# A change to a kernel

A Trainium2 kernel in Tile. Each change is traced through the code before it is run; then its result is given, and at the end why.

## The inputs

From the reference program:

~~~python
kernel_name = 'mk_adaln_d2_jaxref_r8_c41b63'
~~~

The reference program's inputs, by name, type and shape:

~~~text
L0_attn_x: float32 [8, 512, 128]
L0_attn_Wq: float32 [128, 128]
L0_attn_bq: float32 [128]
L0_attn_Aq: float32 [8, 128]
L0_attn_Bq: float32 [128, 8]
L0_attn_Wk: float32 [128, 128]
L0_attn_bk: float32 [128]
L0_attn_Ak: float32 [8, 128]
L0_attn_Bk: float32 [128, 8]
L0_attn_Wv: float32 [128, 128]
L0_attn_bv: float32 [128]
L0_attn_Av: float32 [8, 128]
L0_attn_Bv: float32 [128, 8]
L0_attn_Wo: float32 [128, 128]
L0_attn_bo: float32 [128]
L0_attn_Ao: float32 [8, 128]
L0_attn_Bo: float32 [128, 8]
L0_ffn_w_router: float32 [8, 128]
L0_ffn_W1: float32 [8, 512, 128]
L0_ffn_b1: float32 [8, 512]
L0_ffn_W2: float32 [8, 128, 512]
L0_ffn_b2: float32 [8, 128]
L0_ffn_Ws1: float32 [512, 128]
L0_ffn_bs1: float32 [512]
L0_ffn_Ws2: float32 [128, 512]
L0_ffn_bs2: float32 [128]
L0_c: float32 [8, 128]
L0_wmod: float32 [128, 768]
L1_attn_conv_w: float32 [128, 1, 4]
L1_attn_conv_b: float32 [128]
L1_attn_Win: float32 [128, 80]
L1_attn_b_in: float32 [80]
L1_attn_Wout: float32 [16, 128]
L1_attn_b_out: float32 [128]
L1_attn_A_log: float32 [16]
L1_ffn_dw_kernel: float32 [128, 1, 3]
L1_ffn_dw_bias: float32 [128]
L1_ffn_pw_w: float32 [128, 128]
L1_ffn_pw_b: float32 [128]
L1_ffn_router_w: float32 [8, 128]
L1_ffn_router_b: float32 [8]
L1_ffn_expert_w: float32 [8, 128, 128]
L1_ffn_expert_b: float32 [8, 128]
L1_ffn_out_w: float32 [128, 128]
L1_ffn_out_b: float32 [128]
L1_ffn_norm_w: float32 [128]
L1_ffn_ff_down_w: float32 [32, 128]
L1_ffn_ff_down_b: float32 [32]
L1_ffn_ff_up_w: float32 [128, 32]
L1_ffn_ff_up_b: float32 [128]
L1_c: float32 [8, 128]
L1_wmod: float32 [128, 768]
~~~

## The kernel

This version passes the check below. Parts that the changes do not touch are left out, as marked.

~~~python
import math
from contextlib import ExitStack
import concourse.bass as bass
import concourse.tile as tile
from concourse import mybir
from concourse.masks import make_identity
from concourse._compat import with_exitstack
from concourse.bass import IndirectOffsetOnAxis
FP = mybir.dt.float32
I32 = mybir.dt.int32
U32 = mybir.dt.uint32
AF = mybir.ActivationFunctionType
ALU = mybir.AluOpType
AX = mybir.AxisListType
PSUM = bass.MemoryType.PSUM
B, S, D = 8, 512, 128
P = 128
NC4 = S // P
NT = B * NC4
NE, NF = 8, 4
HD = 8
QSCALE = 1.0 / math.sqrt(HD)
LORA_SCALE = 2.0
MOE_SCALE = 1.0 / math.sqrt(1.0 + 2.0 / 8.0)
A_EPS = 1e-4
BLK = 256
PB = (6, 2)
PC = tuple(n * NC4 for n in PB)
CAP = tuple(n * S for n in PB)
NBLK = tuple(2 * n * S // BLK + NE - 1 for n in PB)
def home(b):
    return (0, b) if b < PB[0] else (1, b - PB[0])
COLS = {}
# ... lines 34 to 41 left out
NCOLS = _n
class InOrder:
    def __init__(self, engine, pin):
        self.engine, self.pin = engine, pin
    def __getattr__(self, name):
        call = getattr(self.engine, name)
        return lambda *args, **kwargs: self.pin(call(*args, **kwargs))
# ... lines 49 to 69 left out
):
    nc = tc.nc
    pin = tc.keep_in_program_order
    V, A, G, Q = (InOrder(e, pin) for e in (nc.vector, nc.scalar, nc.gpsimd, nc.sync))
    T = nc.tensor
    const = ctx.enter_context(tc.tile_pool(name="const", bufs=1))
    stat = ctx.enter_context(tc.tile_pool(name="stat", bufs=4))
    def ct(shape, name):
        return const.tile(shape, FP, tag=name, name=name)
# ... lines 79 to 81 left out
    def load_x(b):
        Q.dma_start(out=xs[b], in_=x_in[b].rearrange("(c p) d -> p c d", p=P))
# ... lines 84 to 111 left out
    def col(name, i=0, n=1):
        a = COLS[name][0] + i
        return pc[:, a : a + n]
# ... lines 115 to 120 left out
    before = ct([P, P], "before")
# ... lines 122 to 152 left out
    def new_stats(name):
        return ct([P, NT, 2], f"mv_{name}"), ct([P, NT], f"rstd_{name}")
    def stats(xap, mv, b):
        for c in range(NC4):
            st = stat.tile([P, 6], FP, tag="bnst", name="bnst")
            V.bn_stats(st, xap[:, c, :])
            V.bn_aggr(mv[:, b * NC4 + c, :], st)
    def modulate(dst, pt, mod, ks, kc, b):
        A.activation(
            dst,
            pt.rearrange("p c t -> p (c t)"),
            AF.Identity,
            bias=mod[:, ks, b : b + 1],
            scale=mod[:, kc, b : b + 1],
        )
    def folded(out, src):
# ... lines 169 to 172 left out
        while n > 1:
            n //= 2
            if n > 1:
                dst = stat.tile([P, NC4 * NE * n], FP, tag=f"fold{n}", name=f"fold{n}", bufs=1)[:, 0 : flat_n * n]
# ... lines 177 to 182 left out
    def ranks(p, pool, on):
# ... lines 184 to 186 left out
        gt = pool.tile(shape, FP, tag="rk_gt", name="rk_gt", bufs=1)
        eq = pool.tile(shape, FP, tag="rk_eq", name="rk_eq", bufs=1)
# ... lines 189 to 192 left out
        rk = pool.tile([P, NC4, NE], FP, tag="rk", name="rk")
# ... lines 194 to 198 left out
    def bc8(t):
        return t.unsqueeze(2).to_broadcast([P, NC4, NE])
    def root_begin(r, var, eps, scale=None, on=None):
        on = on or V
        v = stat.tile([P, NC4], FP, tag="var4", name="var4", bufs=8)
        if scale is None:
            on.tensor_scalar(v, var, eps, None, ALU.add)
        else:
            on.tensor_scalar(v, var, scale, eps, ALU.mult, ALU.add)
        G.tensor_tensor(r, v, mhalf, ALU.pow)
        return v
    def root_end(r, v, on=None):
        on = on or V
        if on is V:
            q = stat.tile([P, NC4], FP, tag="var4", name="q4", bufs=8)
            V.tensor_tensor(q, r, r, ALU.mult)
            V.scalar_tensor_tensor(q, q, -0.5, v, ALU.mult, ALU.mult)
            V.scalar_tensor_tensor(r, q, 1.5, r, ALU.add, ALU.mult)
        else:
            on.tensor_tensor(v, v, r, ALU.mult)
            on.tensor_tensor(v, v, r, ALU.mult)
            on.tensor_scalar(v, v, -0.5, 1.5, ALU.mult, ALU.add)
            on.tensor_tensor(r, r, v, ALU.mult)
    dram = ctx.enter_context(tc.tile_pool(name="rows", bufs=1, space=bass.MemoryType.DRAM))
    x_rows = [dram.tile([NE * CAP[h], D], FP, tag=f"x_rows{h}", name=f"x_rows{h}") for h in range(2)]
    y_rows = [dram.tile([NBLK[h] * BLK, D], FP, tag=f"y_rows{h}", name=f"y_rows{h}") for h in range(2)]
    g_rows = [dram.tile([NE, S], FP, tag=f"g_rows{b}", name=f"g_rows{b}") for b in range(B)]
    m_rows = [dram.tile([B, D], FP, tag=f"m_rows{k}", name=f"m_rows{k}") for k in range(9)]
    h_chan = [dram.tile([P, S], FP, tag=f"h_chan{b}", name=f"h_chan{b}") for b in range(B)]
    mv1, rs1 = new_stats("l0a")
    mv2, rs2 = new_stats("l0f")
    LEAD = 6
    STEPS = 4 * 4 * B
    ES = 28
    kp = ctx.enter_context(tc.tile_pool(name="kp", bufs=1, side="right"))
    route_cm = tc.tile_pool(name="fr", bufs=2, side="right")
    fr = route_cm.__enter__()
    with tc.tile_pool(name="at", bufs=2) as at, tc.tile_pool(name="sc", bufs=4, space=PSUM) as psc, tc.tile_pool(
        name="mx", bufs=2, space=PSUM
    ) as pmx:
        ate_cm = tc.tile_pool(name="ate", bufs=1)
        ate = ate_cm.__enter__()
        vaugs = []
        for i in range(2):
            va = ate.tile([P, NC4, 16, 32], FP, tag=f"vaug{i}", name=f"vaug{i}")
# ... lines 244 to 246 left out
        def pair(name):
            return pmx.tile([P, 2, S], FP, tag="mx", name=name)
        def bank(name):
            return psc.tile([P, NC4, P], FP, tag="sc", name=name)
        def flat(ps):
            return ps.rearrange("p c t -> p (c t)")
        def early(shape, name):
            return ate.tile([shape[0], S], FP, tag="es", name=name, bufs=ES)[:, 0 : shape[1]]
        wq_sb = early([P, S], "wq_sb")
        A.dma_start(out=wq_sb, in_=wqkvo.rearrange("p n d -> p (n d)"))
# ... lines 257 to 272 left out
        def silu_c():
            A.activation(sc_t, col("c0", 0, 16), AF.Silu)
# ... lines 275 to 289 left out
        def clamp(mod, scale):
            for k in (2, 5):
                g = mod[:, k, :]
                mag = stat.tile([P, B], FP, tag="mag", name="mag")
                V.scalar_tensor_tensor(mag, g, -1.0, g, ALU.mult, ALU.max)
                V.tensor_scalar(mag, mag, 0.25, None, ALU.max)
                V.tensor_scalar(g, g, 0.0, 2.0, ALU.is_ge, ALU.mult)
                V.scalar_tensor_tensor(g, g, -1.0, mag, ALU.add, ALU.mult)
            if scale is not None:
                V.tensor_scalar(mod[:, 5, :], mod[:, 5, :], scale, None, ALU.mult)
        def low_rank():
            pl = bank("plr")
            for n in range(4):
                q = slice(n * D, (n + 1) * D)
                pin(T.matmul(pl[:, n, :], lhsT=lora_sb[0][:, q], rhs=lora_sb[1][:, q], start=True, stop=True))
            V.scalar_tensor_tensor(
                wqk.rearrange("p n d -> p (n d)"), flat(pl), LORA_SCALE, wq_sb, ALU.mult, ALU.add
            )
            V.tensor_scalar(bqs, col("bq"), QSCALE, None, ALU.mult)
        gab = ct([P, B], "gab")
        def out_bias():
            pe = bank("pe0")
            pin(T.matmul(pe[:, 0, 0:1], lhsT=wqk[:, 3, :], rhs=col("bv"), start=True, stop=True))
            V.tensor_add(boe, pe[:, 0, 0:1], col("bo"))
            V.tensor_scalar(gab, mod0[:, 2, :], boe, None, ALU.mult)
        def mod_rows(src, n):
            pg = bank("prow")
            pin(T.matmul(pg[0:B, 0, :], lhsT=src, rhs=ident, start=True, stop=True))
            row = early([B, D], "mrow")
            A.copy(row, pg[0:B, 0, :])
            Q.dma_start(out=m_rows[n], in_=row)
        def mod_rows_in(dst, n):
            Q.dma_start(out=dst, in_=m_rows[n].partition_broadcast(P))
        batch, group, es_of, part_of = {}, {}, {}, {}
        def load_stats(b, c):
            st = stat.tile([P, 6], FP, tag="bnst", name="bnst")
            V.bn_stats(st, xs[b][:, c, :])
            V.bn_aggr(mv1[:, b * NC4 + c, :], st)
        def load_root(b, step=None):
            r = rs1[:, b * NC4 : (b + 1) * NC4]
            if step != 1:
                batch["root"] = root_begin(r, mv1[:, b * NC4 : (b + 1) * NC4, 1], 1e-5, on=V if b == 0 else G)
            if step != 0:
                root_end(r, batch.pop("root"), on=V if b == 0 else G)
        def keep_busy(n):
            ps = bank("idle")
            for _ in range(n):
                pin(T.matmul(ps[:, 0, :], lhsT=ident, rhs=ident, start=True, stop=True))
        def load_batch(b, step):
            if step == 0:
                xh = ate.tile([P, NC4, D], FP, tag="xh", name="xh")
# ... lines 341 to 348 left out
            else:
# ... lines 350 to 353 left out
                ht = ate.tile([P, S], FP, tag="ht", name="ht")
                modulate(ht, pt, mod0, 0, 1, b)
                batch[b]["ht"] = ht
        def project_batch(b, step):
            d = batch[b]
            if step == 0:
                d["ps"] = ps = pair("pqk")
                for n in range(2):
                    pin(T.matmul(ps[:, n, :], lhsT=wqk[:, n, :], rhs=d["ht"], start=True, stop=True))
                d["q"] = ate.tile([P, S], FP, tag="qf", name="qf", bufs=2)
                A.activation(d["q"], ps[:, 0, :], AF.Identity, bias=bqs, scale=QSCALE)
            else:
                d["k"] = ate.tile([P, S], FP, tag="kf", name="kf", bufs=2)
                A.activation(d["k"], d.pop("ps")[:, 1, :], AF.Identity, bias=col("bk"))
# ... lines 368 to 380 left out
        def split(g):
            b, m = g // 4, g % 4
            sp = (m + 1) % 4
            qt = ate.tile([P, S], FP, tag="qt", name="qt", bufs=3)
            kt = ate.tile([P, S], FP, tag="kt", name="kt", bufs=3)
            (V if g == 0 else G).tensor_scalar(qt, batch[b]["q"], mask[:, m : m + 1], zero, ALU.mult, ALU.add)
            G.tensor_scalar(kt, batch[b]["k"], mask[:, m : m + 1], spare[:, sp : sp + 1], ALU.mult, ALU.add)
            group[g] = (qt, kt)
# ... lines 389 to 423 left out
        def max_done(g):
            qt, _ = group[g]
            pt = bank("pmt")
            for c in range(NC4):
                pin(T.transpose(pt[:, c, :], mpads[g % 4][:, c, :], ident))
            V.scalar_tensor_tensor(qt, flat(pt), -1.0, qt, ALU.mult, ALU.add)
# ... lines 430 to 444 left out
        def exps(t, found):
            for j, ps in found:
                es = ate.tile([P, S], FP, tag="es", name="es", bufs=ES)
                A.activation(es, ps, AF.Exp)
                es_of[t, j] = es
        def weigh(g, qc):
# ... lines 451 to 464 left out
            if qc == 0:
                part_of[g] = at.tile([P, NC4, P], FP, tag="part", name="part")
            A.copy(part_of[g][:, qc, :], ps[:, 0, :])
        def normalise(g):
# ... lines 469 to 473 left out
            if m == 0:
                batch[b]["o"] = at.tile([P, NC4, D], FP, tag="o", name="o", bufs=1)
            p4 = pt.rearrange("p c (j r) -> p c j r", r=32)
            rd = stat.tile([P, NC4, 4], FP, tag="rd", name="rd")
# ... lines 478 to 480 left out
        def channels_back(b):
            o = batch[b]["o"]
            pt = bank("pot")
            for c in range(NC4):
                pin(T.transpose(pt[:, c, :], o[:, c, :], ident))
            ot = at.tile([P, S], FP, tag="ot", name="ot", bufs=1)
            A.copy(ot, flat(pt))
            wo = at.tile([P, D], FP, tag="wo", name="wo")
            G.tensor_tensor(wo, wqk[:, 3, :], ga_rows[:, b, :], ALU.mult)
            batch[b]["ot"], batch[b]["wo"] = ot, wo
        def out_proj(b):
            d = batch.pop(b)
            py = bank("py")
            for c in range(NC4):
                pin(T.matmul(py[:, c, :], lhsT=d["ot"][:, c * P : (c + 1) * P], rhs=d["wo"], start=True, stop=True))
            V.tensor_add(xs[b], xs[b], py)
        def out_stats(b, c):
            st = stat.tile([P, 6], FP, tag="bnst", name="bnst")
            V.bn_stats(st, xs[b][:, c, :])
            V.bn_aggr(mv2[:, b * NC4 + c, :], st)
        after = {}
        def at_slot(s, do):
            after.setdefault(s, []).append(do)
        for g in range(4 * B):
# ... lines 505 to 540 left out
        for h in range(2):
            def kept(shape, name, kind=FP):
                return kp.tile(shape, kind, tag=f"{name}{h}", name=f"{name}{h}")
# ... lines 544 to 560 left out
        def tokens(b, step):
            toks = half[home(b)[0]]["tok"]
            if step == 0:
                r4, m4 = rs2[:, b * NC4 : (b + 1) * NC4], mv2[:, b * NC4 : (b + 1) * NC4, :]
                root_end(r4, root_begin(r4, m4[:, :, 1], 1e-5, on=G), on=G)
                nm = chosen["nm"] = stat.tile([P, NC4], FP, tag="nm", name="nm")
                G.tensor_tensor(nm, m4[:, :, 0], r4, ALU.mult)
                G.tensor_scalar(nm, nm, -1.0, None, ALU.mult)
            elif step <= NC4:
                if step == 1:
                    toks[b] = fr.tile([P, NC4, D], FP, tag="tok", name="tok", bufs=3)
# ... lines 572 to 583 left out
        def turn(b):
            tok = half[home(b)[0]]["tok"][b]
            pt = bank("ptf")
            for c in range(NC4):
                pin(T.transpose(pt[:, c, :], tok[:, c, :], ident))
            hf = fr.tile([P, S], FP, tag="hf", name="hf", bufs=1)
            A.copy(hf, flat(pt))
            Q.dma_start(out=h_chan[b], in_=hf)
            half[home(b)[0]]["hf"] = hf
        def route(b):
            h, j = home(b)
            hh, i4 = half[h], slice(NC4 * j, NC4 * j + NC4)
            pl = bank("pl")
            for c in range(NC4):
                pin(
                    T.matmul(
                        pl[:, c, 0:NE], lhsT=hh["hf"][:, c * P : (c + 1) * P], rhs=wrout_sb[:, 0, :], start=True, stop=True
                    )
                )
            A.copy(hh["probs"][:, i4, :], pl[:, :, 0:NE])
        def choose(b, step):
# ... lines 605 to 607 left out
            if step == 0:
                mx = stat.tile([P, NC4], FP, tag="mx4", name="mx4")
# ... lines 610 to 613 left out
            elif step == 2:
                sm = stat.tile([P, NC4], FP, tag="sm4", name="sm4")
# ... lines 616 to 620 left out
            else:
                rk = chosen.pop("rk")
                sel = chosen[b] = fr.tile([P, NC4, NE], FP, tag="sel", name="sel")
# ... lines 624 to 628 left out
                tmp = fr.tile([P, 2, NC4, NE], FP, tag="tmp", name="tmp")
                G.tensor_tensor(tmp, which, pr.unsqueeze(1).to_broadcast([P, 2, NC4, NE]), ALU.mult)
                folded(hh["gates"][:, :, i4], tmp)
        def place(b, step):
            h, j = home(b)
            hh, i4 = half[h], slice(NC4 * j, NC4 * j + NC4)
            if step == 0:
# ... lines 636 to 640 left out
                cnt = fr.tile([P, 2, NC4 * NE], FP, tag="cnt", name="cnt")
                A.copy(cnt, ps[:, 0:2, 0 : NC4 * NE])
                chosen["cnt"] = cnt
            elif step == 1:
# ... lines 645 to 647 left out
                inc = chosen["inc"] = fr.tile([P, NE, NC4], FP, tag="inc", name="inc")
# ... lines 649 to 651 left out
            else:
                inc = chosen.pop("inc")
                tmp = fr.tile([P, 2, NC4, NE], FP, tag="tmp", name="tmp")
# ... lines 655 to 657 left out
                ux = chosen["ux", b] = fr.tile([P, 2, NC4], U32, tag="ux", name="ux")
                G.tensor_copy(ux, hh["xrows"][:, :, i4])
        def scatter(b, n):
            h, _ = home(b)
            c, k = n // 2, n % 2
            pin(
                nc.gpsimd.indirect_dma_start(
                    out=x_rows[h],
                    out_offset=IndirectOffsetOnAxis(ap=chosen["ux", b][:, k, c : c + 1], axis=0),
                    in_=half[h]["tok"][b][:, c, :],
                    in_offset=None,
                )
            )
        TABLE = 3 + NF
        blocks = {}
        def table(h, step):
            hh, n, j = half[h], NBLK[h], CAP[h] // BLK
            shape = [P, n, NE]
            def tt(m, name):
                return fr.tile([P, NBLK[0] * NE], FP, tag=name, name=name, bufs=1)[:, 0:m]
            if step == 0:
                own = stat.tile([P, NE], FP, tag="own", name="own")
                V.scalar_tensor_tensor(own, count[:, 0:NE], -float(CAP[h]), hh["next"], ALU.mult, ALU.add)
                cmp = tt(NE * j, "cmp").rearrange("p (e j) -> p e j", j=j)
                steps = stat.tile([P, CAP[0] // BLK], FP, tag="steps", name="steps")[:, 0:j]
# ... lines 683 to 689 left out
                ends = stat.tile([P, NE], FP, tag="ends", name="ends")
# ... lines 691 to 693 left out
                ahead = stat.tile([P, NE], FP, tag="ahead", name="ahead")
# ... lines 695 to 710 left out
                V.tensor_copy(hh["of"], of)
# ... lines 712 to 728 left out
        def rows_back(h):
            hh = half[h]
            shape = [P, 2, PC[h], NE]
            tmp = fr.tile([P, 2 * PC[0] * NE], FP, tag="tmph", name="tmph", bufs=1)[:, 0 : 2 * PC[h] * NE]
            tmp = tmp.rearrange("p (k c e) -> p k c e", k=2, e=NE)
            V.tensor_tensor(
                tmp, hh["which"], hh["shift"].unsqueeze(1).unsqueeze(1).to_broadcast(shape), ALU.mult
            )
            yr = stat.tile([P, 2, PC[0]], FP, tag="yr", name="yr", bufs=1)[:, :, 0 : PC[h]]
            V.tensor_reduce(yr, tmp, AX.X, ALU.add)
            V.tensor_tensor(hh["yrows"], yr, hh["xrows"], ALU.add)
        def fill(h, i, n):
            wide = x_rows[h].rearrange("(p r) d -> p (r d)", p=P).rearrange("p (k s) -> p k s", s=P)
            Q.dma_start(out=wide[:, i : i + n, :], in_=zeros.unsqueeze(1).to_broadcast([P, n, P]))
# ... lines 743 to 755 left out
        def slot(s):
            t, half_ = s // 2, s % 2
            u = t + LEAD
            if t < 0 <= u and half_ == 0:
                maxima_first(u)
            found = scores(t, half_) if 0 <= t < STEPS else []
            reduce = maxima(u, 1 - half_) if 0 <= t and u < STEPS else None
            exps(t, found)
            if reduce is not None:
                reduce()
            for do in after.get(s, []):
                do()
        mv3, rs3 = new_stats("l1a")
        mv4, rs4 = new_stats("l1f")
        events = {}
        def when(t, do, *args):
            events.setdefault(t, []).append(lambda: do(*args))
        def lt(shape, name, tag=None, bufs=1):
            return lw.tile(shape, FP, tag=tag or name, name=name, bufs=bufs)
        def b4(b):
            return slice(NC4 * b, NC4 * b + NC4)
        shared, turned = {}, {}
        def routed(h, i):
            def locate(it):
                it["e"], it["r"] = (
                    nc.values_load(
                        half[h][name][0:1, i : i + 1],
                        engines=[mybir.EngineType.SP],
                        min_val=0,
                        max_val=most,
                        skip_runtime_bounds_check_because="held to the last one by a minimum",
                    )
                    for name, most in (("of", NE - 1), ("row0", NE * CAP[h] - BLK))
                )
            def fetch(it):
                if "r" not in it:
                    locate(it)
                it["xg"] = fr.tile([P, 2, D], FP, tag="xg", name="xg", bufs=4)
                Q.dma_start(out=it["xg"], in_=x_rows[h][bass.ds(it["r"], BLK), :].rearrange("(c p) d -> p c d", p=P))
            def fetch_1(it):
                it["w1"] = fr.tile([P, NF * P], FP, tag="w1b", name="w1b", bufs=3)
                Q.dma_start(out=it["w1"], in_=w1t[:, bass.ds(it["e"], 1), :].rearrange("p o f -> p (o f)"))
            def fetch_2(it):
                it["w2"] = fr.tile([P, NF, D], FP, tag="w2b", name="w2b", bufs=3)
                Q.dma_start(
                    out=it["w2"].rearrange("p f d -> p (f d)"),
                    in_=w2t[:, bass.ds(it["e"], 1), :, :].rearrange("p o f d -> p (o f d)"),
                )
            def turn_in(it):
                ps = bank("pxt")
                for c in range(2):
                    pin(T.transpose(ps[:, c, :], it["xg"][:, c, :], ident))
                it["x"] = fw.tile([P, BLK], FP, tag="xt", name="xt", bufs=3)
                V.tensor_copy(it["x"], flat(ps)[:, 0:BLK])
            def leave(it, py):
                yb = fw.tile([P, 2, D], FP, tag="yb", name="yb", bufs=3)
                A.copy(yb, py[:, 0:2, :])
                Q.dma_start(
                    out=y_rows[h][BLK * i : BLK * (i + 1), :].rearrange("(c p) d -> p c d", p=P), in_=yb
                )
# ... lines 816 to 825 left out
        def everyone(b, i):
            h, j = home(b)
            hh = half[h]
            def fetch(it):
                if i == 0:
                    turned[b] = fw.tile([P, S], FP, tag="hl", name="hl", bufs=3)
                    Q.dma_start(out=turned[b], in_=h_chan[b])
                it["w1"], it["w2"] = ws1, ws2
                it["x"] = turned[b][:, BLK * i : BLK * (i + 1)]
            def turn_in(it):
                pg = bank("pgt")
                c0 = NC4 * j + 2 * i
                for c in range(2):
                    pin(T.transpose(pg[0 : NE + 1, c, :], hh["gate"][:, c0 + c, :], ident))
                it["gt"] = fw.tile([NE + 1, BLK], FP, tag="gt", name="gt", bufs=4)
                V.tensor_copy(it["gt"], flat(pg)[0 : NE + 1, 0:BLK])
            def first(it, py):
                for c in range(2):
                    pin(
                        T.matmul(
                            py[:, c, :],
                            lhsT=it["gt"][:, c * P : (c + 1) * P],
                            rhs=b2_sb,
                            start=(c == 0),
                            stop=False,
                            skip_group_check=True,
                        )
                    )
            def leave(it, py):
                if i == 0:
                    shared[b] = lt([P, NC4, D], "sh", bufs=B)
                A.copy(shared[b][:, 2 * i : 2 * i + 2, :], py[:, 0:2, :])
# ... lines 858 to 868 left out
        def up(it):
            ph = pair("ph").rearrange("p a (b t) -> p (a b) t", t=BLK)
            for f in range(NF):
                pin(T.matmul(ph[:, f, :], lhsT=it["w1"][:, f * P : (f + 1) * P], rhs=it["x"], start=True, stop=True))
            it["hid"] = fw.tile([P, NF, BLK], FP, tag="hid", name="hid")
            for f in range(NF):
                A.activation(it["hid"][:, f, :], ph[:, f, :], AF.Gelu_apprx_tanh, bias=it["bias"](f))
# ... lines 876 to 891 left out
        gathered = {}
        def gather(b, n):
            c, k = n // 2, n % 2
            h, j = home(b)
# ... lines 896 to 923 left out
        def two_stats(b, mv, i):
            for c in (2 * i, 2 * i + 1):
                st = stat.tile([P, 6], FP, tag="bnst", name="bnst")
                V.bn_stats(st, xs[b][:, c, :])
                V.bn_aggr(mv[:, b * NC4 + c, :], st)
        k1 = {}
        def rows_out(src, n):
            pg = bank("prow")
            pin(T.matmul(pg[0:B, 0, :], lhsT=src, rhs=ident, start=True, stop=True))
            row = lt([P, S], "mrow", tag="gt1", bufs=2)[0:B, 0:D]
            A.copy(row, pg[0:B, 0, :])
            Q.dma_start(out=m_rows[n], in_=row)
        def rows_in(dst, n):
            for k, d in enumerate(dst):
                w = B // len(dst)
                Q.dma_start(out=d, in_=m_rows[n][w * k : w * k + w, :].partition_broadcast(P))
        def scaled_rows(k, c, n):
            g = stat.tile([P, B], FP, tag="mag", name="gcol")
            V.tensor_scalar(g, mod1[:, k, :], col(c), None, ALU.mult)
            rows_out(g, n)
# ... lines 944 to 987 left out
        def pointwise():
            pwk = k1["pwk"] = lt([P, 3, D], "pwk")
            for t in range(3):
                V.tensor_scalar(pwk[:, t, :], l1w_sb[:, 0, :], col("dw_k", t), None, ALU.mult)
            pp = flat(bank("ppb"))
            pin(T.matmul(pp[:, 0:1], lhsT=l1w_sb[:, 0, :], rhs=col("dw_bias"), start=True, stop=True))
            pwb = k1["pwb"] = lt([P, 1], "pwb")
            V.tensor_add(pwb, pp[:, 0:1], col("pw_b"))
            pwb2 = k1["pwb2"] = lt([P, 1], "pwb2")
            V.tensor_scalar(pwb2, pwb, 0.5, None, ALU.mult)
        held = {}
        def centre(b, mv, rs, v):
            r = rs[:, b4(b)]
            root_end(r, v)
            nm = stat.tile([P, NC4], FP, tag="nm", name="nm")
            V.scalar_tensor_tensor(nm, mv[:, b4(b), 0], -1.0, r, ALU.mult, ALU.mult)
            xh = lt([P, NC4, D], "xh", bufs=2)
            for c in range(NC4):
                A.activation(
                    xh[:, c, :], xs[b][:, c, :], AF.Identity, bias=nm[:, c : c + 1], scale=r[:, c : c + 1]
                )
            return xh
        def channels(b, xh, ks, kc, lead, tail):
            hq = lt([P, S + 2], "hq", bufs=3)
            if lead:
                G.memset(hq[:, 0:lead], 0.0)
            if tail:
                G.memset(hq[:, lead + S : lead + S + tail], 0.0)
            pt = bank("ptn")
            for c in range(NC4):
                pin(T.transpose(pt[:, c, :], xh[:, c, :], ident))
            modulate(hq[:, lead : lead + S], pt, mod1, ks, kc, b)
            return hq
        GROUPS = ((0, 1, 2, 3), (4, 5), (6, 7))
        def place_in_group(b):
            h = next(h for h, g in enumerate(GROUPS) if b in g)
            j = GROUPS[h].index(b)
            return h, slice(32 * (j // 2), 32 * (j // 2) + 32), j % 2
        def ssm_root(b):
            held["v3", b] = root_begin(rs3[:, b4(b)], mv3[:, b4(b), 1], 1e-5)
        def ssm_centre(b):
            held["xh", b] = centre(b, mv3, rs3, held.pop(("v3", b)))
        def ssm_bias(b):
            G.tensor_tensor(xs[b], xs[b], gab_rows[:, b : b + 1, :].to_broadcast([P, NC4, D]), ALU.add)
        def ssm_channels(b):
            held["hp", b] = channels(b, held.pop(("xh", b)), 0, 1, 1, 1)
        def ssm_conv(b, step):
            hp, n = held["hp", b], S - 1
            if step == 0:
                xc = held["xc", b] = lt([P, S], "xc", bufs=2)
                G.memset(xc[:, n:S], 0.0)
                V.tensor_scalar(xc[:, 0:n], hp[:, 0:n], col("conv_w", 0), col("conv_b"), ALU.mult, ALU.add)
            xc = held["xc", b]
            for k in (2 * step, 2 * step + 1):
                if k > 0:
                    V.scalar_tensor_tensor(
                        xc[:, 0:n], hp[:, k : k + n], col("conv_w", k), xc[:, 0:n], ALU.mult, ALU.add
                    )
            if step == 1:
                held.pop(("hp", b))
        def ssm_project(h, s):
            if s == 0:
                for name in ("dl", "bi", "ci"):
                    held[name] = lt([P, S], name)[0 : 16 * len(GROUPS[h]), :]
            ps = flat(bank("pj"))
            for i in range(2):
                xc = held.pop(("xc", GROUPS[h][2 * s + i]))
                for k in range(3):
                    pin(
                        T.matmul(
                            ps[32 * k : 32 * k + 32, :],
                            lhsT=k1["wip"][:, k, i, :],
                            rhs=xc,
                            start=(i == 0),
                            stop=(i == 1),
                        )
                    )
            for k, name in enumerate(("dl", "bi", "ci")):
                A.copy(held[name][32 * s : 32 * s + 32, :], ps[32 * k : 32 * k + 32, :])
        def chained(h, name, tag=None):
            held[name] = lt([P, S], name, tag=tag)[0 : 16 * len(GROUPS[h]), :]
            return held[name]
        def of_states(h, name, i=0):
            return k1[name][0 : 16 * len(GROUPS[h]), i : i + 1]
        def chain_1(h, step):
            dl = held["dl"]
            if step == 0:
                V.tensor_scalar(dl, dl, of_states(h, "bias"), None, ALU.add)
                u = chained(h, "u")
                V.scalar_tensor_tensor(u, dl, -1.0, dl, ALU.mult, ALU.min)
            else:
                u = held["u"]
                A.activation(u, u, AF.Exp)
                A.activation(u, u, AF.Ln, bias=ones[0 : 16 * len(GROUPS[h]), 0:1])
        def chain_2(h, step):
            dl, u = held["dl"], held["u"]
            if step == 0:
                V.scalar_tensor_tensor(dl, dl, 0.0, u, ALU.max, ALU.add)
                da = chained(h, "da")
                G.tensor_scalar(da, dl, of_states(h, "asm"), None, ALU.mult)
                ts = chained(h, "ts")
                G.tensor_scalar(ts, da, 1.0 / 6.0, 0.5, ALU.mult, ALU.add)
                G.tensor_tensor(ts, ts, da, ALU.mult)
                G.tensor_scalar(ts, ts, 1.0, of_states(h, "small"), ALU.add, ALU.mult)
            else:
                A.activation(chained(h, "ab"), dl, AF.Exp, scale=of_states(h, "an"))
        def chain_3(h, step):
            if step == 0:
                bs = chained(h, "bs", "da")
                V.tensor_scalar(bs, held["ab"], -1.0, of_states(h, "inva"), ALU.add, ALU.mult)
            else:
                bs = held["bs"]
                V.tensor_add(bs, bs, held["ts"])
                V.scalar_tensor_tensor(bs, held["bi"], of_states(h, "bias", 1), bs, ALU.add, ALU.mult)
        def chain_4(h):
            hh, ci = held["u"], held["ci"]
            V.tensor_tensor_scan(hh, held["ab"], held["bs"], 0.0, ALU.mult, ALU.add)
            V.scalar_tensor_tensor(ci, ci, of_states(h, "bias", 2), hh, ALU.add, ALU.mult)
        def out_weights(h):
            for b in GROUPS[h]:
                _, r, i = place_in_group(b)
                wo = held["wo", b] = lt([P, D], "wo1", bufs=4)
                G.tensor_tensor(wo[r, :], k1["wop"][r, i, :], ga_rows[r, b, :], ALU.mult)
        def ssm_out(b):
            _, r, _ = place_in_group(b)
            wo = held.pop(("wo", b))
            py = bank("py1")
            for c in range(NC4):
                pin(
                    T.matmul(
                        py[:, c, :], lhsT=held["ci"][r, c * P : (c + 1) * P], rhs=wo[r, :], start=True, stop=True
                    )
                )
            V.tensor_add(xs[b], xs[b], py)
        x1s, ffn = {}, {}
        def ffn_root(b):
            held["v4", b] = root_begin(rs4[:, b4(b)], mv4[:, b4(b), 1], 1e-5)
        def ffn_centre(b):
            held["xh", b] = centre(b, mv4, rs4, held.pop(("v4", b)))
        def ffn_bias(b):
            G.tensor_tensor(xs[b], xs[b], cb_rows[:, b : b + 1, :].to_broadcast([P, NC4, D]), ALU.add)
        def ffn_channels(b):
            held["hq", b] = channels(b, held.pop(("xh", b)), 3, 4, 2, 0)
        def ffn_pointwise(b):
            hq = held.pop(("hq", b))
            pw = flat(bank("pw"))
            for t in range(3):
                pin(T.matmul(pw, lhsT=k1["pwk"][:, t, :], rhs=hq[:, t : t + S], start=(t == 0), stop=(t == 2)))
            x1 = flat(lt([P, NC4, D], "x1", tag="sh", bufs=B))
            sl = lt([P, S], "sl", tag="xc", bufs=2)
            if b in GROUPS[0]:
                th = lt([P, S], "th", tag="gt1", bufs=2)
                A.activation(th, pw, AF.Tanh, bias=k1["pwb2"], scale=0.5)
                V.tensor_scalar(sl, pw, k1["pwb"], 0.5, ALU.add, ALU.mult)
                V.scalar_tensor_tensor(sl, th, 1.0, sl, ALU.add, ALU.mult)
            else:
                A.activation(sl, pw, AF.Silu, bias=k1["pwb"])
            G.tensor_tensor(x1, hq[:, 2 : S + 2], sl, ALU.add)
            x1s[b] = x1
        def ffn_logits(b):
            x1 = x1s[b]
            pl = bank("pl1")
            for c in range(NC4):
                pin(
                    T.matmul(
                        pl[:, c, 0:NE], lhsT=x1[:, c * P : (c + 1) * P], rhs=wrout_sb[:, 1, :], start=True, stop=True
                    )
                )
            lg = stat.tile([P, NC4, NE], FP, tag="prob", name="lg")
            V.tensor_tensor(lg, pl[:, :, 0:NE], rb_sb.unsqueeze(1).to_broadcast([P, NC4, NE]), ALU.add)
            ffn[b] = {"lg": lg}
        def ffn_ranks(b):
            lg = ffn[b]["lg"]
            shape = [P, NC4, NE, NE]
            pj, pe = lg.unsqueeze(2).to_broadcast(shape), lg.unsqueeze(3).to_broadcast(shape)
            gt = ffn[b]["gt"] = lw.tile(shape, FP, tag="rk_gt", name="rk_gt", bufs=2)
            eq = ffn[b]["eq"] = lw.tile(shape, FP, tag="rk_eq", name="rk_eq", bufs=2)
            V.tensor_tensor(eq, pj, pe, ALU.is_equal)
            G.tensor_tensor(eq, eq, tri.unsqueeze(1).to_broadcast(shape), ALU.mult)
            V.tensor_tensor(gt, pj, pe, ALU.is_gt)
        def ffn_chosen(b):
            f = ffn[b]
            lg, gt = f["lg"], f.pop("gt")
            V.tensor_tensor(gt, gt, f.pop("eq"), ALU.add)
            rk = f["rk"] = lt([P, NC4, NE], "rk", bufs=4)
            V.tensor_reduce(rk, gt, AX.X, ALU.add)
            z = f["z"] = lt([P, NC4, NE], "z", bufs=4)
            V.scalar_tensor_tensor(z, rk, 2.0, lg, ALU.is_lt, ALU.mult)
            sm = stat.tile([P, NC4], FP, tag="sm4", name="sm4")
            V.tensor_reduce(sm, z, AX.X, ALU.add)
            V.scalar_tensor_tensor(z, lg, 2.0, bc8(sm), ALU.mult, ALU.subtract)
        def ffn_tanh(b):
            A.activation(ffn[b]["z"], ffn[b]["z"], AF.Tanh, scale=0.5)
        def ffn_gates(b):
            f = ffn[b]
            z, rk = f.pop("z"), f.pop("rk")
            V.tensor_scalar(z, z, 1.0, 0.5, ALU.add, ALU.mult)
            gate = f["gate"] = stat.tile([P, NC4, NE], FP, tag="gate1", name="gate1")
            V.scalar_tensor_tensor(gate, rk, 2.0, z, ALU.is_lt, ALU.mult)
        def ffn_gates_out(b):
            pg = flat(bank("pgt1"))
            for c in range(NC4):
                pin(T.transpose(pg[0:NE, c * P : (c + 1) * P], ffn[b]["gate"][:, c, :], ident))
            gt = lt([NE, S], "gt1", bufs=2)
            A.copy(gt, pg[0:NE, :])
            Q.dma_start(out=g_rows[b], in_=gt)
        def ffn_spread(b, i):
            g = ffn[b].setdefault("g", [])
            gb = er.tile([P, 2, S], FP, tag="gb", name="gb", bufs=5)
            Q.dma_start(out=gb, in_=g_rows[b][2 * i : 2 * i + 2, :].partition_broadcast(P))
            g.append(gb)
        def sums_of(b):
            return 2 if b < 4 else 4 if b < B - 1 else 1
        def ffn_residual(b):
            f = ffn[b]
            xb = ek.tile([P, S], FP, tag="x1b", name="x1b", bufs=2)
            A.activation(xb, x1s[b], AF.Identity, bias=col("out_b"))
            f["xb"] = xb
        def add_up(b, x, w, start, stop):
            for c in range(NC4):
                pin(
                    T.matmul(
                        ffn[b]["r"][:, c, :],
                        lhsT=x[:, c * P : (c + 1) * P],
                        rhs=w,
                        start=(start and c == 0),
                        stop=stop,
                        skip_group_check=True,
                    )
                )
        def expert_in(b, e):
            pe = flat(bank("pe"))
            pin(T.matmul(pe, lhsT=l1w_sb[:, 2 + e, :], rhs=x1s[b], start=True, stop=True))
            ye = ek.tile([P, S], FP, tag="ye", name="ye", bufs=5)
            A.activation(ye, pe, AF.Silu, bias=col("eb", e))
            ffn[b]["ye", e] = ye
        def expert_gate(b, e):
            f = ffn[b]
            t = f["t", e] = er.tile([P, S], FP, tag="t", name="t", bufs=5)
            V.tensor_tensor(t, f.pop(("ye", e)), f["g"][e // 2][:, e % 2, :], ALU.mult)
            n = 1
            while 2 * n <= sums_of(b) and (e + 1) % (2 * n) == 0:
                G.tensor_tensor(t, f.pop(("t", e - n)), t, ALU.add)
                n *= 2
        def sum_begin(b):
            f = ffn[b]
            f["r"] = pair("r").rearrange("p a (c d) -> p (a c) d", d=D)[:, 0:NC4, :]
            add_up(b, f.pop("xb"), ident, True, False)
        def expert_sum(b, e):
            f = ffn[b]
            if ("t", e) in f:
                add_up(b, f.pop(("t", e)), l1w_sb[:, 1, :], False, e == NE - 1)
        def rms_squares(b):
            f = ffn[b]
            f["ss"] = stat.tile([P, NC4], FP, tag="ss4", name="ss4")
            sq = ek.tile([P, D], FP, tag="sq", name="sq", bufs=1)
            for c in range(NC4):
                A.activation(sq, f["r"][:, c, :], AF.Square, accum_out=f["ss"][:, c : c + 1])
        def rms_root(b):
            f = ffn[b]
            f["rr"] = stat.tile([P, NC4], FP, tag="rr4", name="rr4")
            f["v"] = root_begin(f["rr"], f["ss"], 1e-6, 1.0 / D)
        def rms_scale(b):
            f = ffn[b]
            root_end(f["rr"], f["v"])
            h2 = f["h2"] = ek.tile([P, NC4, D], FP, tag="h2", name="h2", bufs=1)
            for c in range(NC4):
                A.activation(h2[:, c, :], f["r"][:, c, :], AF.Copy, scale=f["rr"][:, c : c + 1])
            f["diag"] = ek.tile([P, D], FP, tag="diag", name="diag", bufs=4)
            G.tensor_scalar(f["diag"], ident, mod1[:, 5, b : b + 1], None, ALU.mult)
            f["up"] = ek.tile([32, D], FP, tag="futg", name="futg", bufs=4)
            G.tensor_tensor(f["up"], fut_sb, mpads[b // 4][0:32, b % 4, :], ALU.mult)
        def rms_turn(b):
            f = ffn[b]
            pt = bank("ph2")
            for c in range(NC4):
                pin(T.transpose(pt[:, c, :], f["h2"][:, c, :], ident))
            f["h2t"] = flat(lt([P, NC4, D], "h2t", tag="sh", bufs=B))
            A.activation(f["h2t"], flat(pt), AF.Copy, scale=col("norm_w"))
        def ff_down(b):
            f = ffn[b]
            pf = flat(bank("pf"))
            pin(T.matmul(pf[0:32, :], lhsT=fdt_sb, rhs=f["h2t"], start=True, stop=True))
            f["ff"] = ek.tile([32, S], FP, tag="ff", name="ff", bufs=4)
            A.activation(f["ff"], pf[0:32, :], AF.Gelu, bias=fdb_sb)
# ... lines 1273 to 1291 left out
        work = [routed(0, i) for i in range(NBLK[0])]
        work += [everyone(b, i) for b in range(PB[0]) for i in range(BLK // P)]
        work += [routed(1, i) for i in range(NBLK[1])]
        work += [everyone(b, i) for b in range(PB[0], B) for i in range(BLK // P)]
        n = len(work)
        last = B - 1
        for (do, *args), t in zip(steps, (7, 9, 9, 10, 10, 11, 12, *range(13, 30))):
            when(t, do, last, *args)
        for i in range(TABLE):
            when(22 + i, table, 1, i)
# ... lines 1302 to 1315 left out
        when(28, pointwise)
        def later(t, us):
            while us > 0:
                us -= 4.0 if t < n else 2.2
                t += 1
            return t
        def chain(h, t, lags):
            steps = ((chain_1, 0), (chain_1, 1), (chain_2, 0), (chain_2, 1), (chain_3, 0), (chain_3, 1), (chain_4,))
            for (do, *args), i in zip(steps, lags):
                when(t + i, do, h, *args)
        def lead_in(b, t):
            when(t, ssm_out, b)
            for i in range(2):
                when(later(t, 2 * i + 1) if t >= n else t, two_stats, b, mv4, i)
            for do, us in (
                (ffn_root, 4), (ffn_centre, 8), (ffn_channels, 12), (ffn_pointwise, 16), (ffn_logits, 22),
                (ffn_ranks, 24), (ffn_chosen, 28), (ffn_tanh, 30), (ffn_gates, 32), (ffn_gates_out, 36),
            ):
                when(later(t, us), do, b)
        base = [n + 5 + NE * b + (5 if b > 5 else 0) for b in range(B)]
        for b in range(B):
            t = base[b]
            for e in range(NE):
                when(t + e, expert_in, b, e)
        for b in range(B):
            t = base[b]
            for e in range(NE):
                when(t + e + 3, expert_gate, b, e)
            for i in range(NE // 2):
                when(max(t - 3 + 2 * i, n + 5), ffn_spread, b, i)
            when(t - 1, ffn_residual, b)
            when(t + 5, ffn_bias, b)
            every = sums_of(b)
            lag = 4 if every == 1 else 5 if every == 2 else 6
            when(t + every - 1 + lag, sum_begin, b)
            for e in range(every - 1, NE, every):
                when(t + e + lag, expert_sum, b, e)
            late = t + NE - 1 + lag
            when(late + 1, rms_squares, b)
            when(late + 2, rms_root, b)
            when(late + (4 if b < last else 3), rms_scale, b)
            when(late + (6 if b < last else 4), rms_turn, b)
        for bs, t in ((range(4), base[5] + NE), (range(4, 7), base[6] + 20), ((7,), base[7] + 16)):
            for b in bs:
                when(t, ff_down, b)
                when(t + 1 + (b - bs[0]), ff_up, b)
        t0 = NBLK[0] + 1
        for k in range(2 * PC[0]):
            when(t0 + (3 * k) // 10, gather, k // 8, k % 8)
        for b, ts in enumerate(
            (
                (36, 37, 38, 39, 40, 41, 47),
                (38, 39, 40, 41, 42, 43, 48),
                (41, 42, 43, 44, 45, 46, 49),
                (43, 44, 45, 46, 47, 48, 50),
                (46, 47, 48, 49, 50, 51, 52),
                (49, 50, 51, 52, 53, 54, 55),
            )
        ):
            for c in range(NC4):
# ... lines 1376 to 1383 left out
                when(ts[5], ssm_conv, b, i)
            when(ts[6], ssm_bias, b)
        when(44, ssm_project, 0, 0)
        when(49, ssm_project, 0, 1)
        when(53, out_weights, 0)
        chain(0, 50, (0, 0, 1, 2, 3, 3, 4))
        for b in GROUPS[0]:
            lead_in(b, 55 + b)
        when(59, ssm_project, 1, 0)
        for k in range(2 * PC[1]):
            when(n - 2 + k // 3, gather, PB[0] + k // 8, k % 8)
        when(n + 8, out_weights, 1)
        chain(1, n + 5, (0, 1, 2, 4, 6, 7, 8))
        lead_in(4, n + 14)
        lead_in(5, n + 18)
        for b, t in ((6, n + 10), (7, n + 13)):
            for c in range(NC4):
                when(t + c, combine, b, c)
            when(t + 4, combine, b, NC4)
# ... lines 1403 to 1406 left out
            when(t + 9, ssm_centre, b)
            when(t + 10, ssm_bias, b)
            when(t + 11, ssm_channels, b)
        when(n + 20, out_weights, 2)
        when(n + 27, ssm_project, 2, 0)
        chain(2, n + 28, (0, 1, 2, 4, 6, 7, 8))
        lead_in(6, n + 37)
        lead_in(7, n + 44)
        LAST = 2 * STEPS + 8
        ahead = ("fetch", 4), ("fetch_1", 3), ("fetch_2", 2)
        first = [(243 + i, i, "locate") for i in range(4)]
        first += [(243 + i, i, what) for i in range(3) for what, d in ahead[1:] if i < d]
        first += [(252 + i, i, "fetch") for i in range(4)]
        for t, i, what in first:
            at_slot(t, lambda i=i, what=what: work[i][what](work[i]))
        for s in range(min(after), LAST):
            slot(s)
        ate_cm.__exit__(None, None, None)
        lw_cm = tc.tile_pool(name="lw", bufs=1, reuse_waits="tile")
        lw = lw_cm.__enter__()
        fw_cm = tc.tile_pool(name="fw", bufs=2, reuse_waits="tile")
        fw = fw_cm.__enter__()
        slots = iter(range(LAST, max(after) + 1))
        work[0]["turn_in"](work[0])
        work[1]["turn_in"](work[1])
        for i in range(n + 1):
# ... lines 1433 to 1447 left out
            if i < n:
                for do in events.pop(i, []):
                    do()
        fw_cm.__exit__(None, None, None)
        route_cm.__exit__(None, None, None)
        ek_cm = tc.tile_pool(name="ek", bufs=1, reuse_waits="tile")
        ek = ek_cm.__enter__()
        er_cm = tc.tile_pool(name="er", bufs=1, side="right", reuse_waits="tile")
# ... lines 1456 to 1462 left out
def kernel(**inputs):
# ... lines 1464 to 1467 left out
    def f(n):
        return a["L0_ffn_" + n]
    def q(n):
        return a["L0_attn_" + n]
    def s(n):
        return a["L1_attn_" + n]
    def g(n):
        return a["L1_ffn_" + n]
# ... lines 1476 to 1506 left out
    for name, v in arrays.items():
        v = np.ascontiguousarray(v)
        feeds[f"in_{name}"] = v
        args.append(nc.dram_tensor(f"in_{name}", v.shape, mybir.dt.from_np(v.dtype), kind="ExternalInput").ap())
    args.append(nc.dram_tensor("out_0", (B, S, D), FP, kind="ExternalOutput").ap())
# ... lines 1512 to 1516 left out
~~~

## The check

Each version is built for the chip and then run in the instruction-level simulator with its race detector on. The run must end, and the outputs must be finite and agree with the reference within bounds. A version can fail by a data race, a semaphore race, a deadlock, NaN or inf, wrong values, a read of memory that it has not written, or a refusal by the build. The simulator fills memory that was never written with NaN and refuses most reads of bytes that still belong to an earlier tile. Tile gives a tile its slot at its first write; tiles of one tag take their slots in the order in which the code first writes them, while other ready work may be reordered; a deadlock over slots is found when the kernel is built.

## Change 1, to the kernel above

~~~diff
--- before.py
+++ after.py
@@ -1062,7 +1062,10 @@
                             stop=(i == 1),
                         )
                     )
-            for k, name in enumerate(("dl", "bi", "ci")):
+            A.activation(
+                held["dl"][32 * s : 32 * s + 32, :], ps[0:32, :], AF.Identity, bias=k1["bias"][32 * s : 32 * s + 32, 0:1]
+            )
+            for k, name in ((1, "bi"), (2, "ci")):
                 A.copy(held[name][32 * s : 32 * s + 32, :], ps[32 * k : 32 * k + 32, :])
         def chained(h, name, tag=None):
             held[name] = lt([P, S], name, tag=tag)[0 : 16 * len(GROUPS[h]), :]
@@ -1070,14 +1073,11 @@
         def of_states(h, name, i=0):
             return k1[name][0 : 16 * len(GROUPS[h]), i : i + 1]
         def chain_1(h, step):
-            dl = held["dl"]
             if step == 0:
-                V.tensor_scalar(dl, dl, of_states(h, "bias"), None, ALU.add)
-                u = chained(h, "u")
-                V.scalar_tensor_tensor(u, dl, -1.0, dl, ALU.mult, ALU.min)
+                A.activation(chained(h, "u"), held["dl"], AF.Abs)
             else:
                 u = held["u"]
-                A.activation(u, u, AF.Exp)
+                A.activation(u, u, AF.Exp, scale=-1.0)
                 A.activation(u, u, AF.Ln, bias=ones[0 : 16 * len(GROUPS[h]), 0:1])
         def chain_2(h, step):
             dl, u = held["dl"], held["u"]
@@ -1134,15 +1134,14 @@
             for t in range(3):
                 pin(T.matmul(pw, lhsT=k1["pwk"][:, t, :], rhs=hq[:, t : t + S], start=(t == 0), stop=(t == 2)))
             x1 = flat(lt([P, NC4, D], "x1", tag="sh", bufs=B))
-            sl = lt([P, S], "sl", tag="xc", bufs=2)
             if b in GROUPS[0]:
                 th = lt([P, S], "th", tag="gt1", bufs=2)
                 A.activation(th, pw, AF.Tanh, bias=k1["pwb2"], scale=0.5)
-                V.tensor_scalar(sl, pw, k1["pwb"], 0.5, ALU.add, ALU.mult)
-                V.scalar_tensor_tensor(sl, th, 1.0, sl, ALU.add, ALU.mult)
+                V.tensor_scalar(x1, pw, k1["pwb"], 0.5, ALU.add, ALU.mult)
+                V.scalar_tensor_tensor(x1, th, 1.0, x1, ALU.add, ALU.mult)
             else:
-                A.activation(sl, pw, AF.Silu, bias=k1["pwb"])
-            G.tensor_tensor(x1, hq[:, 2 : S + 2], sl, ALU.add)
+                A.activation(x1, pw, AF.Silu, bias=k1["pwb"])
+            G.tensor_tensor(x1, hq[:, 2 : S + 2], x1, ALU.add)
             x1s[b] = x1
         def ffn_logits(b):
             x1 = x1s[b]
@@ -1197,7 +1196,7 @@
             Q.dma_start(out=gb, in_=g_rows[b][2 * i : 2 * i + 2, :].partition_broadcast(P))
             g.append(gb)
         def sums_of(b):
-            return 2 if b < 4 else 4 if b < B - 1 else 1
+            return 4 if 4 <= b < B - 1 else 1
         def ffn_residual(b):
             f = ffn[b]
             xb = ek.tile([P, S], FP, tag="x1b", name="x1b", bufs=2)
@@ -1224,7 +1223,8 @@
         def expert_gate(b, e):
             f = ffn[b]
             t = f["t", e] = er.tile([P, S], FP, tag="t", name="t", bufs=5)
-            V.tensor_tensor(t, f.pop(("ye", e)), f["g"][e // 2][:, e % 2, :], ALU.mult)
+            on = G if b < 4 and e % 2 else V
+            on.tensor_tensor(t, f.pop(("ye", e)), f["g"][e // 2][:, e % 2, :], ALU.mult)
             n = 1
             while 2 * n <= sums_of(b) and (e + 1) % (2 * n) == 0:
                 G.tensor_tensor(t, f.pop(("t", e - n)), t, ALU.add)
@@ -1323,16 +1323,22 @@
             steps = ((chain_1, 0), (chain_1, 1), (chain_2, 0), (chain_2, 1), (chain_3, 0), (chain_3, 1), (chain_4,))
             for (do, *args), i in zip(steps, lags):
                 when(t + i, do, h, *args)
-        def lead_in(b, t):
+        out_at = {}
+        def lead_in(b, t, lags=None):
             when(t, ssm_out, b)
             for i in range(2):
                 when(later(t, 2 * i + 1) if t >= n else t, two_stats, b, mv4, i)
-            for do, us in (
-                (ffn_root, 4), (ffn_centre, 8), (ffn_channels, 12), (ffn_pointwise, 16), (ffn_logits, 22),
-                (ffn_ranks, 24), (ffn_chosen, 28), (ffn_tanh, 30), (ffn_gates, 32), (ffn_gates_out, 36),
+            out_at[b] = t + (lags[-1] if lags else later(t, 36) - t)
+            lags = lags or [later(t, us) - t for us in (4, 8, 12, 16, 22, 24, 28, 30, 32, 36)]
+            for do, i in zip(
+                (
+                    ffn_root, ffn_centre, ffn_channels, ffn_pointwise, ffn_logits,
+                    ffn_ranks, ffn_chosen, ffn_tanh, ffn_gates, ffn_gates_out,
+                ),
+                lags,
             ):
-                when(later(t, us), do, b)
-        base = [n + 5 + NE * b + (5 if b > 5 else 0) for b in range(B)]
+                when(t + i, do, b)
+        base = [n + NE * b + (3 if b > 5 else 0) for b in range(B)]
         for b in range(B):
             t = base[b]
             for e in range(NE):
@@ -1341,12 +1347,10 @@
             t = base[b]
             for e in range(NE):
                 when(t + e + 3, expert_gate, b, e)
-            for i in range(NE // 2):
-                when(max(t - 3 + 2 * i, n + 5), ffn_spread, b, i)
-            when(t - 1, ffn_residual, b)
+            when(max(t - 1, n), ffn_residual, b)
             when(t + 5, ffn_bias, b)
             every = sums_of(b)
-            lag = 4 if every == 1 else 5 if every == 2 else 6
+            lag = 4 if b == last else 5 if every == 1 else 6
             when(t + every - 1 + lag, sum_begin, b)
             for e in range(every - 1, NE, every):
                 when(t + e + lag, expert_sum, b, e)
@@ -1367,9 +1371,9 @@
                 (36, 37, 38, 39, 40, 41, 47),
                 (38, 39, 40, 41, 42, 43, 48),
                 (41, 42, 43, 44, 45, 46, 49),
-                (43, 44, 45, 46, 47, 48, 50),
-                (46, 47, 48, 49, 50, 51, 52),
-                (49, 50, 51, 52, 53, 54, 55),
+                (42, 43, 44, 45, 46, 47, 50),
+                (47, 48, 49, 50, 51, 52, 54),
+                (50, 51, 52, 53, 54, 57, 58),
             )
         ):
             for c in range(NC4):
@@ -1384,19 +1388,19 @@
                 when(ts[5], ssm_conv, b, i)
             when(ts[6], ssm_bias, b)
         when(44, ssm_project, 0, 0)
-        when(49, ssm_project, 0, 1)
-        when(53, out_weights, 0)
-        chain(0, 50, (0, 0, 1, 2, 3, 3, 4))
+        when(48, ssm_project, 0, 1)
+        when(51, out_weights, 0)
+        chain(0, 49, (0, 0, 1, 1, 2, 2, 3))
         for b in GROUPS[0]:
-            lead_in(b, 55 + b)
+            lead_in(b, 53 + b, (1, 1, 2, 3, 5, 5, 6, 6, 7, 8))
         when(59, ssm_project, 1, 0)
         for k in range(2 * PC[1]):
-            when(n - 2 + k // 3, gather, PB[0] + k // 8, k % 8)
-        when(n + 8, out_weights, 1)
-        chain(1, n + 5, (0, 1, 2, 4, 6, 7, 8))
-        lead_in(4, n + 14)
-        lead_in(5, n + 18)
-        for b, t in ((6, n + 10), (7, n + 13)):
+            when(n - 3 + k // 3 if k < 8 else n - 5 + k, gather, PB[0] + k // 8, k % 8)
+        when(n + 3, out_weights, 1)
+        chain(1, n, (0, 1, 2, 4, 6, 7, 8))
+        lead_in(4, n + 9)
+        lead_in(5, n + 13)
+        for b, t in ((6, n + 6), (7, n + 10)):
             for c in range(NC4):
                 when(t + c, combine, b, c)
             when(t + 4, combine, b, NC4)
@@ -1407,11 +1411,14 @@
             when(t + 9, ssm_centre, b)
             when(t + 10, ssm_bias, b)
             when(t + 11, ssm_channels, b)
-        when(n + 20, out_weights, 2)
-        when(n + 27, ssm_project, 2, 0)
-        chain(2, n + 28, (0, 1, 2, 4, 6, 7, 8))
-        lead_in(6, n + 37)
-        lead_in(7, n + 44)
+        when(n + 16, out_weights, 2)
+        when(n + 24, ssm_project, 2, 0)
+        chain(2, n + 25, (0, 1, 2, 3, 5, 6, 7))
+        lead_in(6, n + 33)
+        lead_in(7, n + 40)
+        for b in range(B):
+            for i in range(NE // 2):
+                when(max(base[b] - 3 + 2 * i, n, out_at[b] + 1), ffn_spread, b, i)
         LAST = 2 * STEPS + 8
         ahead = ("fetch", 4), ("fetch_1", 3), ("fetch_2", 2)
         first = [(243 + i, i, "locate") for i in range(4)]
~~~

### Trace

1. Hunks in order.
 - `ssm_project`: the `dl` copy becomes an Identity activation, PSUM `ps[0:32]` to `held["dl"][32s:32s+32]`, bias `k1["bias"]`; `bi` and `ci` are still copied.
 - `chain_1`: the add and min go; `u` = Abs(`dl`), then Exp with scale -1.
 - `ffn_pointwise`: `sl` (tag `xc`, 2 slots) goes; `x1` (tag `sh`, 8 slots) is updated in place.
 - `sums_of`: 1 for b<4. `expert_gate`: odd e of b<4 runs on G.
 - `lead_in`: explicit lags, `out_at`. `base` is n+8b (+3 for b>5); `ffn_residual` is clamped to n; spreads are registered last.
 - Retimed: `ts` of batches 3 to 5, projects, chains, gathers, combines, out weights.

2. Constants. NBLK = 24+7 = 31 and 8+7 = 15. Work is 31+12+15+4, so n = 62. Events at one t run in registration order.

3. Is the activation legal and correct? For s=0, rows 0:32 meet bias rows 0:32. For s=1, PSUM rows 0:32 go to rows 32:64 with bias rows 32:64. The old add used `k1["bias"][0:64, 0:1]` on the same `dl` rows, so each row gets the same value. Every operand starts at a 32-partition boundary, and ScalarE may read PSUM and takes a [P,1] bias operand. The old copy already moved rows 0:32 to 32:64. The new point is a bias that starts in another quadrant than the input; no printed line forbids it, and the Trainium skill (ScalarE page) states no equality rule, so a small risk stays.

4. Who writes `k1["bias"]` before t=44, when the old first read was at 50? The writer is in the left-out `states_1`/`states_2`. The `steps` list is timed 7 to 29, and `k1["wip"]` is already needed at 44. The lines placing the bias are not printed; the printed calendar shows no conflict.

5. Arithmetic of `u`. Old: min(-d, d) = -|d|, then exp. New: exp(-1·|d|). They are equal. `chain_2` still reads `held["dl"]` with its bias included. Abs is listed by the Trainium skill (ScalarE) among the fillers in every table set. Values hold.

6. Group 0 calendar. Conv ends at 41, 43, 46, 47 for batches 0 to 3; projects are at 44 and 48. Tag `xc`: batches 0 and 1 release at 44, batches 2 and 3 write at 46 and 47. Batches 4 and 5 write at 52 and 57, after 48, and are read at 59. Without `sl`, nothing else printed between 57 and 59 takes an `xc` slot. Chain 0 ends at 49+3 = 52, out weights are at 51, and `ssm_out(0)` is at 53. `ssm_out(3)` reads `ci` at 56; project(1,0) rewrites the one `ci` slot at 59. That closes.

7. Could `hq` (3 slots) or `xh` (2) be asked for before their readers are traced? `hq`: hp5 at 54, ffn0 at 55, ffn1 at 56, ffn2 at 57. The fourth needs hp5, last read by conv5 at 57; the `ts` loop registers before `lead_in`, so conv5 comes first. ffn3 at 58 needs ffn0, read at 56. `xh`: xh5 at 53, consumed at 54 before ffn_centre(0); at 55 channels(0) precedes centre(1). `rk_gt`: at 59 chosen(0) precedes ranks(1). No wait points forward.

8. Biases on `xs`. `ssm_bias(3)` is at 50, before its output at 56; batch 5 at 58, before n+13. `ffn_bias(4)` at n+37 follows its centre at n+13, and batch 6 at n+56 follows n+37.

9. Gathers. Batch 3 gathers end at 32+93//10 = 41; its `ts` begins at 42. At t=46 the outstanding count is 48-32 = 16 before and after the change. Group 1: gather(6,0) at 59 follows the last routed block, index 57, by two, as t0=32 follows index 30. gather(7,k) runs n+3 to n+10. combine(6,0) is at n+6 and combine(7,c) at n+10+c. All 16 were formerly traced before combine(6), so fewer now wait at once.

10. Tag `sh` in first-write order after shared0 to 5: x1_0 (56) to x1_2 (58), shared6, x1_3 (59), shared7, x1_4 (n+17), h2t_0 (n+18), x1_5 (n+21), h2t_1 (n+26), h2t_2 (n+34), x1_6 (n+41), h2t_3 (n+42), x1_7 (n+48), h2t_4 (n+51). Comparing each with the tile eight back in this order, to see that at most eight are live: for x1_5 it is x1_0 (last read n+7), for h2t_1 x1_1 (n+15), for h2t_3 x1_3 (n+31), for h2t_5 at n+59 h2t_0 (ff_down at n+48, ff_up at n+49). All readers come first. The exact turn of shared6 and 7 is in left-out lines, but combine(7) ends by n+14.

11. Does a spread or gate run ahead of its data? b=0: gates_out at 61, spreads at 62, 62, 63, 65; gate e at 65+e. b=6: gates_out n+50, spreads n+51, 51, 52, 54; gates from n+54, with e=6 at n+60. b=7: gates_out n+57, spreads n+58, 58, 60, 62; gates from n+62. Tag `gb`, 5 slots: (b+1, i=1) at base+7 follows (b, 0), read at base+4. (7,2) at n+60 follows (6,1), read at n+57. Closed.

12. Tags `ye` and `t`, 5 slots each. `ye`: in at base+e, read at base+e+3. `t` for b<4: gate at base+e+3, sum at base+e+5. For b=4 to 6, t7 is read at base+13 and its slot is next taken no sooner than base+15. With `sums_of`=1 the while loop never runs and all eight `t` are summed, so the linear result stands. The odd gate on G has SBUF operands only.

13. PSUM `r` on tag `mx`, 2 slots: begin at n+5, 13, 21, 29, 41, 49, 60, 63; last reads at n+16, 24, 32, 40, 49, 57. r5 at n+49 takes r3 (n+40), r6 takes r4, r7 at n+63 takes r5 (n+57).

14. `diag`, 4 slots: rms_scale(4) at n+45+4 = n+49 is registered before ff_up(0), also n+49, the presumed reader of `diag` 0. Can G block T? Between them T has sum_begin(5) and expert_sum(5,3), whose G adds were issued at n+46, ahead of the blocked G write; gate(5,6) is V alone. No lead-in event of batch 6 or 7 falls on n+49 (n+33 gives 48 and 50; n+40 gives 48 and 51). So T reaches ff_up(0) unaided; the inside of `ff_up` is left out.

15. Pools. `ek` and `er` users start at n: expert_in(0), residual max(n-1,n), spreads max(...,n). Both pools open after the loop.

16. Weighing. No printed line leads to a certain fault. The riskiest new access is the earlier bias read, first at 44 and then at 48 with its shifted quadrant; row mapping and 32-aligned starts support it, with its writer unseen. Step 14's same-slot order is closed by the G adds preceding at n+46. The forecast is a pass.

Verdict before the run: it passes the check (chance of passing: 82 in 100).

### Result

The version passed the check. It also gave the right result on a Trainium2 chip.

## Why change 1 passed

A near version deadlocked:

~~~text
DeadlockException: Deadlock detected!
Tile sl_10807 (needed by I-10810, InstTensorScalarPtr from kernel.py::48) is waiting for a slot of tag 'xc' of pool 'lw' (bufs=2); all of that tag's slots are held by xc_10544, xc_10796.
If the tiles on a line above must be live at the same time, raise bufs= for their tag or give some of them another tag.
  line 1517, in kernel: with tile.TileContext(nc) as tc:
~~~

From that version to this one:

~~~diff
--- before.py
+++ after.py
@@ -1135,13 +1135,12 @@
                 pin(T.matmul(pw, lhsT=k1["pwk"][:, t, :], rhs=hq[:, t : t + S], start=(t == 0), stop=(t == 2)))
             x1 = flat(lt([P, NC4, D], "x1", tag="sh", bufs=B))
-            sl = lt([P, S], "sl", tag="xc", bufs=2)
             if b in GROUPS[0]:
                 th = lt([P, S], "th", tag="gt1", bufs=2)
                 A.activation(th, pw, AF.Tanh, bias=k1["pwb2"], scale=0.5)
-                V.tensor_scalar(sl, pw, k1["pwb"], 0.5, ALU.add, ALU.mult)
-                V.scalar_tensor_tensor(sl, th, 1.0, sl, ALU.add, ALU.mult)
+                V.tensor_scalar(x1, pw, k1["pwb"], 0.5, ALU.add, ALU.mult)
+                V.scalar_tensor_tensor(x1, th, 1.0, x1, ALU.add, ALU.mult)
             else:
-                A.activation(sl, pw, AF.Silu, bias=k1["pwb"])
-            G.tensor_tensor(x1, hq[:, 2 : S + 2], sl, ALU.add)
+                A.activation(x1, pw, AF.Silu, bias=k1["pwb"])
+            G.tensor_tensor(x1, hq[:, 2 : S + 2], x1, ALU.add)
             x1s[b] = x1
         def ffn_logits(b):
@@ -1325,8 +1324,10 @@
             for (do, *args), i in zip(steps, lags):
                 when(t + i, do, h, *args)
+        out_at = {}
         def lead_in(b, t, lags=None):
             when(t, ssm_out, b)
             for i in range(2):
                 when(later(t, 2 * i + 1) if t >= n else t, two_stats, b, mv4, i)
+            out_at[b] = t + (lags[-1] if lags else later(t, 36) - t)
             lags = lags or [later(t, us) - t for us in (4, 8, 12, 16, 22, 24, 28, 30, 32, 36)]
             for do, i in zip(
@@ -1347,6 +1348,4 @@
             for e in range(NE):
                 when(t + e + 3, expert_gate, b, e)
-            for i in range(NE // 2):
-                when(max(t - 3 + 2 * i, n), ffn_spread, b, i)
             when(max(t - 1, n), ffn_residual, b)
             when(t + 5, ffn_bias, b)
@@ -1375,5 +1374,5 @@
                 (42, 43, 44, 45, 46, 47, 50),
                 (47, 48, 49, 50, 51, 52, 54),
-                (50, 51, 52, 53, 54, 56, 57),
+                (50, 51, 52, 53, 54, 57, 58),
             )
         ):
@@ -1418,4 +1417,7 @@
         lead_in(6, n + 33)
         lead_in(7, n + 40)
+        for b in range(B):
+            for i in range(NE // 2):
+                when(max(base[b] - 3 + 2 * i, n, out_at[b] + 1), ffn_spread, b, i)
         LAST = 2 * STEPS + 8
         ahead = ("fetch", 4), ("fetch_1", 3), ("fetch_2", 2)
~~~

The tightest point is tag `xc`, two slots. `ssm_conv` of batches 4 and 5 fills both, and only `when(59, ssm_project, 1, 0)` reads and frees them.

In the near version conv 4 ends at 52, conv 5 at 56, and `ffn_pointwise(0)` also comes at 56, registered later. `sl = lt([P, S], "sl", tag="xc", bufs=2)` then needs a third slot at its first write. The message fits: held by `xc_10544` and `xc_10796` (likely batches 4 and 5), needed by I-10810, an `InstTensorScalarPtr`, likely `V.tensor_scalar(sl, pw, ...)` of batch 0. The cycle closes on the pinned TensorE order: `ffn_logits(0)` at 58 needs `x1`, hence `sl`, and stands before the project at 59.

Writing into `x1` removes the request. Conv 5 at 57 alone would not help: it still precedes `ffn_pointwise(1)` at 57, and `ffn_logits(1)` at 59 is registered before the project (not run).

The first kernel also had `sl` with both slots held: pointwise 0 came at 59, but its logits at 61, so TensorE could reach the project at 59. The deciding rule, slots at first write plus program order, comes from the section on the check, the code and the message.

The trace in hindsight. The forecast was right. Step 6 decided it with "Without `sl`, nothing else printed between 57 and 59 takes an `xc` slot", but it did not work out the TensorE cycle that `sl` would have caused, and step 16 ranked the earlier bias read as riskiest.

Step 4 rests on unseen lines, and its `steps` list proves nothing about the bias: `when(t, do, last, *args)` calls it with batch 7. Step 7 takes the earlier stages of `ts` (batch 5 at 53 and 54) from left-out lines; steps 9, 10 and 14 lean on `combine`, the loop over `work` and `ff_up`, whose deciding lines are left out.

The pass in simulator and on the chip settles the doubts of steps 3 and 4 for this kernel.

To carry over. When retiming work around a shared tag, list the tiles live at each first write, then check whether the freeing read stands behind a consumer of the waiting tile on the same in-order engine. Moving one writer by a slot may only shift the cycle to the next batch.
